# A change to a kernel

A Trainium2 kernel in raw Bass. Each change is traced through the code before it is run; then its result is given, and at the end why.

## The kernel

This version passes the check below. Parts that the changes do not touch are left out, as marked.

~~~python
from contextlib import ExitStack
import concourse.bass as bass
from concourse import mybir
FP32 = mybir.dt.float32
INT32 = mybir.dt.int32
INT16 = mybir.dt.int16
BF16 = mybir.dt.bfloat16
ALU = mybir.AluOpType
ACT = mybir.ActivationFunctionType
AX = mybir.AxisListType
P = 128
TILES = 8
SLOTS = 5
RING = 3
WIN = 72
SLIM = 40
SLIM_ROUNDS = 19
FAR = 2.0 ** 50
NEG = -1e30
SLOPE = 0.2
# ... lines 21 to 26 left out
def gnn(nc, x, src, dst, edge_attr, w0, att_src, att_dst, bias0, w_pre, b_pre, w1, b1, w2, b2, out):
    N, D = x.shape
    E = src.shape[0]
    GE = P * TILES
    GROUPS = -(-E // GE)
    ROUNDS = (GROUPS - 1) // SLOTS
    LAST = GROUPS - 1
    LAST_E = E - LAST * GE
    LAST_T = next(t for t in range(1, TILES + 1) if LAST_E % t == 0 and LAST_E // t <= P)
    assert LAST == ROUNDS * SLOTS and LAST_T == TILES // 2
    D1 = D + 1
# ... lines 38 to 43 left out
    NP = CHUNKS * CN
# ... lines 45 to 50 left out
    MB = 3
# ... lines 52 to 62 left out
    MAXW = -(-(N - 1) // SLIM)
    BITS = N.bit_length()
    ctx = ExitStack()
    with ctx:
        def sb(name, shape, dt=FP32):
            return ctx.enter_context(nc.sbuf_tensor(name, shape, dt))
        def sem(name):
            return ctx.enter_context(nc.semaphore(name))
# ... lines 71 to 74 left out
        iota = sb("iota", [P, NP], mybir.dt.int16)
        node = sb("node", [P, 2 * NP])
        adst, peak = node[:, 0:NP], node[:, NP:2 * NP]
        acc = sb("acc", [D1, NP])
        x1 = sb("x1", [P, NP // P, D2])
        src_i = sb("src_i", [P, SLOTS, TILES], INT32)
        src_last = sb("src_last", [P, LAST_T], INT32)
        src_next = sb("src_next", [P, SLOTS, TILES], INT32)
        dst_i = sb("dst_i", [P, SLOTS, TILES], INT32)
        rows = sb("rows", [P, SLOTS, TILES * D2])
# ... lines 85 to 94 stand in the diff
        fade = sb("fade", [D1, SLOTS, WIN])
        fade_x = sb("fade_x", [D1, WIN])
        onehot_x = sb("onehot_x", [P, TILES * WIN])
        no_node = sb("no_node", [P, TILES], INT32)
        far_dst = sb("far_dst", [P, SLOTS, TILES])
        ident = sb("ident", [P, P])
        ones = sb("ones", [P, P])
        zeros = sb("zeros", [P, P])
# ... lines 103 to 128 left out
        mv = sb("mv", [P, 1, 2 * CB])
        var = sb("var", [P, 2, CB])
        rstd = sb("rstd", [P, 1, CB])
        newton = sb("newton", [P, CB])
# ... lines 133 to 138 stand in the diff
        more = sb("more", [TG, 2, MAXW])
        extra = sb("extra", [TG, 2])
        line = sb("line", [1, 2, GROUPS])
        upto = sb("upto", [1, GROUPS])
        run = sb("run", [1, GROUPS])
        win_tab = sb("win_tab", [1, 3, GROUPS + 1], INT32)
# ... lines 145 to 170 left out
        pair = ctx.enter_context(nc.psum_tensor("pair", [P, 2, 512], FP32))
        bank = [ctx.enter_context(nc.psum_tensor(f"bank{i}", [P, 512], FP32)) if i not in (3, 4) else pair[:, i - 3, :]
# ... lines 173 to 225 left out
        class Edge:
            def __init__(self, n):
                self.src = sems(f"e{n}_src", SLOTS)
                self.dst = sems(f"e{n}_dst", SLOTS)
                self.attr = sems(f"e{n}_attr", SLOTS)
                self.rows = sems(f"e{n}_rows", SLOTS)
                self.free = sem(f"e{n}_free")
                self.pad = sem(f"e{n}_pad")
                self.acc = sem(f"e{n}_acc")
                self.v = sem(f"e{n}_v")
        class Top:
            def __init__(self, n):
                self.top = sem(f"{n}_top")
                self.topt = sem(f"{n}_topt")
                self.away = sem(f"{n}_away")
                self.diag = sem(f"{n}_diag")
                self.topb = sem(f"{n}_topb")
                self.score = sem(f"{n}_score")
                self.slope = sem(f"{n}_slope")
                self.given = sem(f"{n}_given")
                self.shift = sem(f"{n}_shift")
                self.newp = sem(f"{n}_newp")
                self.newpb = sem(f"{n}_newpb")
# ... lines 249 to 261 left out
        e0, e1 = Edge(0), Edge(1)
        t0, tx = Top("t0"), Top("tx")
        x0_acc, x1_acc = sem("x0_acc"), sem("x1_acc")
        x0_v, x1_v = sem("x0_v"), sem("x1_v")
        e0_far = sem("e0_far")
        e0_part = sem("e0_part")
        e0_score = sem("e0_score")
# ... lines 269 to 274 stand in the diff
            return pair[:, 0:n // (TILES // 2), 0:TILES // 2 * w].rearrange("p h (j n) -> p h j n", n=w)
        p_node, p_node2 = bank[6], bank[7]
        p_half, p_half2, p_half3 = (bank[6], bank[7]), (bank[5], bank[2]), (bank[0], bank[1])
        p_line = bank[7][0:1, 0:2 * GROUPS]
        p_begun = bank[7][0:2 * MCHUNKS, 2 * GROUPS:2 * GROUPS + TG]
        p_since = bank[7][0:1, 0:2 * MCHUNKS]
        p_acc1, px_acc1 = bank[6][0:D, MN:MN + WIN], bank[6][0:D, 0:WIN]
# ... lines 282 to 291 left out
        def tiles_of(g):
            return LAST_T if g is LAST else TILES
        def wide(t, w, n=TILES):
            return t[:, 0:n * w].rearrange("p (j n) -> p j n", j=n)
        def over_tiles(t, w, n=TILES):
            return t[:, None, :].broadcast_to([P, n, w])
        def over_window(t, w, n=TILES):
            return t[:, 0:n, None].broadcast_to([P, n, w])
        def by_half(t, w, n=TILES):
            return t[:, 0:n * w].rearrange("p (h j n) -> p h j n", j=TILES // 2, n=w)
# ... lines 302 to 305 left out
        def first(it):
            return isinstance(it, int) and it == 0
        def second(it):
            return isinstance(it, int) and it == 1
        def x_here(eng, c):
            for i, (a, b) in enumerate(parts):
                if a <= c < b:
                    eng.wait_ge(s_x[i], 16)
            if c == CHUNKS - 1:
                eng.wait_ge(s_x[-1], 16)
        def groups(eng, body, after_round=None, alone=0):
            def one(it, w, then):
                for u in range(SLOTS):
                    body(it * SLOTS + u, it, u, (w,) * (SLOTS - u) + (then,) * (u + 1))
                if after_round:
                    after_round(it)
            for it in range(alone):
                one(it, SLIM, SLIM)
            with eng.Fori(alone, SLIM_ROUNDS - 1) as it:
                one(it, SLIM, SLIM)
            one(SLIM_ROUNDS - 1, SLIM, WIN)
            with eng.Fori(SLIM_ROUNDS, ROUNDS - 1) as it:
# ... lines 328 to 333 stand in the diff
        def due_chunks(eng, k):
            return eng.value_load(due_tab[0:1, bass.ds(k, 1)], min_val=0, max_val=(MCHUNKS + 1) * DUE)
        def due(eng, k, body, packed=None):
            if packed is None:
                packed = due_chunks(eng, k)
            with eng.If((packed & (DUE - 1)) > 0):
                if eng not in due_regs:
                    due_regs[eng] = eng.alloc_register("due"), eng.alloc_register("chunk")
                n_reg, chunk_reg = due_regs[eng]
                eng.reg_alu(n_reg, packed, DUE - 1, ALU.bitwise_and)
                eng.reg_alu(chunk_reg, packed, DUE.bit_length() - 1, ALU.logical_shift_right)
                with eng.Fori(0, eng.snap(n_reg, min_val=0, max_val=MCHUNKS)):
                    body(eng.snap(chunk_reg, min_val=0, max_val=MCHUNKS - 1))
                    eng.reg_add(chunk_reg, chunk_reg, 1)
        def rest(eng, body, last, packed=None):
# ... lines 349 to 380 left out
        class Steps:
            def __init__(self, eng, s, base, most):
                self.eng, self.s, self.base, self.n, self.most = eng, s, base, 0, most
            def step(self, ins):
                self.n += 1
                assert self.n <= self.most
# ... lines 387 to 392 stand in the diff
            def done(self):
                assert self.n == self.most
        block = ctx.enter_context(nc.Block())
        @block.sync
        def _(sp):
            def indices(to, of, u, landed):
                sp.dma_start(to[:, u, :], of[u * GE:(u + 1) * GE].rearrange("(p j) -> p j", j=TILES)).then_inc(landed, 16)
# ... lines 400 to 413 left out
            for u in range(SLOTS):
                sp.wait_ge(e0.src[u], 16)
                sp.dma_start(src_next[:, u, :],
                             src[(SLOTS + u) * GE:(SLOTS + u + 1) * GE].rearrange("(p j) -> p j", j=TILES))\
                    .then_inc(e0.src[u], 16)
            sp.dma_start(w_prex[0:D, :], w_pre).then_inc(s_w, 16)
            sp.dma_start(w_prex[D:D1, :], b_pre.rearrange("(a d) -> a d", a=1)).then_inc(s_w, 16)
# ... lines 421 to 424 left out
            sp.dma_start(w0x[D:D1, 0:D], bias0.rearrange("(a d) -> a d", a=1)).then_inc(s_w, 16)
            sp.wait_ge(s_fill, 2)
            sp.dma_start(acc[D:D1, :].rearrange("o (a b) -> o a b", b=P), ones[0:NP // P, :]).then_inc(s_w, 16)
# ... lines 428 to 434 left out
                sp.wait_ge(a_row, CHUNKS)
                sp.dma_start(table0[(CHUNKS - 1) * CN:N, :], x1[0:LAST_N, (CHUNKS - 1) * CB, :]).then_inc(a_st, 16)
            def load_edges(e, attrs):
# ... lines 438 to 444 stand in the diff
                        sp.dma_start(dst_i[:, u, :], no_node[:, :]).then_inc(e.pad, 16)
                        sp.wait_ge(e.pad, 16)
                    elif attrs or not second(it):
                        sp.dma_start(src_i[0:m, u, 0:t], src[bass.ds(g * GE, n)].rearrange("(p j) -> p j", j=t))\
                            .then_inc(e.src[u], 16)
                    sp.dma_start(dst_i[0:m, u, 0:t], dst[bass.ds(g * GE, n)].rearrange("(p j) -> p j", j=t))\
                        .then_inc(e.dst[u], 16)
                    if attrs:
                        sp.dma_start(attr[0:m, u, 0:t * D],
                                     edge_attr[bass.ds(g * GE, n), :].rearrange("(p j) d -> p (j d)", j=t))\
                            .then_inc(e.attr[u], 16)
                return body
            def load_booked(g, u):
                cut = P * (TILES - 1)
                sp.wait_ge(e1.free, g + 1)
                sp.dma_start(src_i[:, u, 0:TILES - 1], src[bass.ds(g * GE, cut)].rearrange("(p j) -> p j", j=TILES - 1))\
                    .then_inc(e1.src[u], 16)
                sp.dma_start(dst_i[:, u, 0:TILES - 1], dst[bass.ds(g * GE, cut)].rearrange("(p j) -> p j", j=TILES - 1))\
                    .then_inc(e1.dst[u], 16)
                sp.dma_start(dst_i[:, u, TILES - 1:TILES], dst[bass.ds(g * GE + cut, P)].rearrange("(p j) -> p j", j=1))\
                    .then_inc(e1.dst[u], 16)
                sp.dma_start(attr[:, u, 0:(TILES - 1) * D],
                             edge_attr[bass.ds(g * GE, cut), :].rearrange("(p j) d -> p (j d)", j=TILES - 1))\
                    .then_inc(e1.attr[u], 16)
                sp.dma_start(attr[:, u, (TILES - 1) * D:TILES * D], edge_attr[bass.ds(g * GE + cut, P), :])\
                    .then_inc(e1.attr[u], 16)
            def load_booked_src(it):
                sp.wait_ge(g_src16, it + 1)
                for k in range(BOOKED):
                    at = ((it + (it is not ROUNDS - 1)) * SLOTS + k) * GE + P * (TILES - 1)
# ... lines 475 to 513 left out
            sp.wait_ge(e0.free, GROUPS + SLOTS)
# ... lines 515 to 520 left out
        def _(pool):
            pool.memset(ident[:, :], 0.0).then_inc(s_const, 1)
# ... lines 523 to 527 left out
            pool.iota(steps_i[:, 0, :], pattern=[[SLIM, MAXW]], base=SLIM, channel_multiplier=0)
            pool.iota(steps_i[:, 1, :], pattern=[[WIN, MAXW]], base=WIN, channel_multiplier=0).then_inc(s_const, 1)
            pool.iota(key_i[:, :], pattern=[[P, NB]], base=0, channel_multiplier=1)
            pool.iota(iota[:, 0:CN], pattern=[[1, CN]], base=0, channel_multiplier=0).then_inc(s_const, 1)
            pool.wait_ge(s_const, 4)
            def gather(e, table, width):
# ... lines 534 to 540 stand in the diff
                                .then_inc(e.rows[u], 16)
                        return
                    pool.wait_ge(e.src[u], 16 * (it + 1))
                    pool.sem_inc(g_go, 1)
                    if e is e0 and first(it):
# ... lines 546 to 569 left out
        def _(act):
# ... lines 571 to 590 left out
            def turned(c, u, r):
                act.wait_ge(a_t, c + 1)
                act.activation(acc[0:D, columns(c)], bank[6][0:D, :], ACT.Copy).then_inc(a_tc, 1)
            def columns0(c, u, r):
                act.wait_ge(a_col, c + 1)
                act.activation(adst[:, columns(c)], bank[u][:, :], ACT.Copy)
                act.activation(zcol[:, u, :], bank[3 + u][:, :], ACT.Copy, scale=SLOPE).then_inc(a_colc, 1)
            act.sem_inc(a_tc, 1)
            every_chunk((1, turned), (0, columns0))
            act_lo = [act.alloc_register(f"window{u}") for u in range(SLOTS)]
            def away(g, it, u, w):
                first = act.value_load(win_tab[0:1, 0, bass.ds(g, 1)], min_val=0, max_val=(MAXW + 1) << BITS)
                act.reg_alu(act_lo[u], first, (1 << BITS) - 1, ALU.bitwise_and)
                lo = act.snap(act_lo[u], min_val=0, max_val=N - 1)
# ... lines 605 to 612 stand in the diff
                lo = act.snap(act_lo[u], min_val=0, max_val=N - 1)
                act.wait_ge(t0.shift, g + 1)
                act.activation(p_dst[:, 0:w], adst[:, bass.ds(lo, w)], ACT.Copy)
                if first(it):
                    act.wait_ge(e0_score, g + 1)
# ... lines 618 to 648 stand in the diff
                act.activation(unused[:, k:k + 1], zeros[0:1, 0:1], f)
            def middle(c, blocks=MB):
                table_for(ACT.Tanh, 0)
                act.wait_ge(m_rden, c + 1)
                for b in range(blocks):
                    last = act.activation(rowu[:, 0, b * D:(b + 1) * D], p_node[:, b * D1:b * D1 + D], ACT.Tanh,
                                          scale=rden[:, 0, b:b + 1])
# ... lines 656 to 662 left out
                act.activation(colw[0:D, 0, 0:blocks * P], p_node2[0:D, 0:blocks * P], ACT.Copy).then_inc(m_colw, 1)
                act.wait_ge(m_colw, c + 1)
                act.activation(acc[0:D, nodes(c, blocks)], colw[0:D, 0, 0:blocks * P], ACT.Copy).then_inc(m_acc, 1)
# ... lines 666 to 677 left out
            def middle_last(c):
                table_for(ACT.Tanh, 0)
                for k, (a, b) in enumerate(HALVES):
                    act.wait_ge(m_rden, c + 1 + k)
                    for i in range(a, b):
                        last = act.activation(rowu[:, 0, i * D:(i + 1) * D],
                                              p_half[k][:, (i - a) * D1:(i - a) * D1 + D], ACT.Tanh,
                                              scale=rden[:, 0, i:i + 1])
# ... lines 686 to 689 left out
                for k, (a, b) in enumerate(HALVES):
                    act.wait_ge(m_x1t, c + 1 + k)
                    act.activation(colw[0:D, 0, cols((a, b))], p_half[k][0:D, 0:HALF * P], ACT.Copy).then_inc(m_colw, 1)
# ... lines 693 to 701 left out
                act.activation(acc[0:D, nodes(c, REST_B)], colw[0:D, 0, 0:REST_B * P], ACT.Copy).then_inc(m_acc, 1)
                act.activation(x1[:, bass.ds(c * MB, REST_B), 0:D], by_block(xs[:, 0, :]), ACT.Copy)
            act.sem_inc(t0.w, 1)
            act.sem_inc(m_st, 16)
            act.sem_inc(f_st, 16)
# ... lines 707 to 714 stand in the diff
            groups(act, weights, middle_due, alone=2)
            rest(act, middle, middle_last)
            def final(c, blocks=MB):
# ... lines 718 to 746 left out
            def feed(g, it, u):
                act.wait_ge(e1_msg, g + 1)
                act.wait_ge(e1.dst[u], loaded1(it, u))
                act.activation(p_dst1, dst_i[:, u, :], ACT.Copy)
                act.wait_ge(e1.attr[u], loaded1(it, u))
                act.activation(p_attr, attr[:, u, :], ACT.Copy).then_inc(e1_fed, 1)
# ... lines 753 to 758 left out
            def ahead(g, it, u, ws):
                if first(it):
                    if u == 0:
                        shorten_src(it)
                    for c in MARKED[u]:
                        act.wait_ge(h_in[min(c, ERA - 2)], 16 if c < ERA - 2 else 48)
                        act.activation(tab[:, piece(c), 0, :], h32[:, piece(c), :], ACT.Copy).then_inc(h_hi, 1)
                        act.wait_ge(h_rest, c + 1)
                        act.activation(tab[:, piece(c), 1, :], h32[:, piece(c), :], ACT.Copy).then_inc(h_mid, 1)
# ... lines 768 to 773 left out
            act.sem_inc(e1_msg, 1)
            act.sem_inc(g_src16, 1)
# ... lines 776 to 781 left out
        def _(pe):
# ... lines 783 to 785 left out
            pe.transpose(bank[7][0:D, 0:D], w0x[0:D, 0:D], ident[0:D, 0:D]).then_inc(s_prep, 1)
            pe.wait_ge(s_prepc, 1)
            pe.matmul(bank[7][0:D, 128:130], w0t[:, :], att[:, :], start=True, stop=True).then_inc(s_prep, 1)
            pe.wait_ge(s_prepc, 2)
            pe.matmul(bank[7][:, 256:256 + D], att_wide[:, :], w0t[:, :], start=True, stop=True).then_inc(s_prep, 1)
# ... lines 791 to 797 left out
            def by_column(c, u, r):
# ... lines 799 to 802 left out
                pe.matmul(bank[3 + u][:, :], w0both[:, :], xt, start=True, stop=True).then_inc(a_col, 1)
            def lines(c, u, r):
                if c == AT_LINES:
                    pe.wait_ge(s_tab0, 1)
                    for k, n in enumerate(TAB_G):
                        pe.matmul(p_line[:, k * SLIM_G:k * SLIM_G + n], low[:, k:k + 1], ident[0:TG, 0:n],
                                  start=True, stop=True)
                        pe.matmul(p_line[:, GROUPS + k * SLIM_G:GROUPS + k * SLIM_G + n], extra[:, k:k + 1],
                                  ident[0:TG, 0:n], start=True, stop=True)
                    pe.transpose(p_begun, begun[:, :, :].rearrange("p c k -> p (c k)"), ident[0:TG, 0:TG])\
                        .then_inc(s_line, 1)
                if c == AT_WINDOWS + 1:
                    pe.wait_ge(s_begun, 1)
                    pe.matmul(p_since, begun_col[:, :], ident[0:2 * MCHUNKS, 0:2 * MCHUNKS], start=True, stop=True)\
# ... lines 817 to 829 stand in the diff
                                     start=j == 0, stop=j == most - 1)
# ... lines 831 to 854 stand in the diff
                    last = pe.matmul(p_node[:, b * D1:(b + 1) * D1], colv[:, 0, b * P:(b + 1) * P], w0x[:, :],
                                     start=True, stop=True)
                last.then_inc(m_t, 1)
                pe.wait_ge(m_x1, c + 1)
                for b in range(blocks):
                    last = pe.transpose(p_node2[0:D, b * P:(b + 1) * P], xs[:, 0, b * D:(b + 1) * D], ident[:, :])
                last.then_inc(m_x1t, 1)
                pe.wait_ge(m_colw, c + 1)
                for b in range(blocks):
                    last = pe.matmul(p_node2[:, b * D:(b + 1) * D], colw[:, 0, b * P:(b + 1) * P], w_prex[:, :],
# ... lines 865 to 872 stand in the diff
            def middle_last(c):
                for k, (a, b) in enumerate(HALVES):
                    pe.wait_ge(m_col, c + 1 + k)
                    for i in range(a, b):
                        last = pe.matmul(p_half[k][:, (i - a) * D1:(i - a + 1) * D1], colv[:, 0, i * P:(i + 1) * P],
# ... lines 878 to 894 left out
            pe.matmul(p_acc1, zeros[:, 0:D], zeros[:, 0:WIN], start=True, stop=True).then_inc(e1.acc, 1)
# ... lines 896 to 923 left out
            def gather_sum(g, it, u, ws):
# ... lines 925 to 935 left out
                with pe.If(further > 0):
                    before = pe.value_load(win_tab[0:1, 2, bass.ds(g, 1)], min_val=0, max_val=GROUPS * MAXW)
# ... lines 938 to 948 left out
            def final_last(c):
                for k, half in enumerate(HALVES):
                    if k == 0:
                        pe.wait_ge(f_var, c + 1)
                    pe.matmul(p_half[k][0:D, 0:HALF * P], w1s[:, :],
                              acc[0:D, c * MN + half[0] * P:c * MN + half[1] * P], start=True, stop=True).then_inc(f_y1, 1)
# ... lines 955 to 966 left out
        def _(v):
            v.sem_inc(e0.free, SLOTS - 1)
            v.sem_inc(e1.free, SLOTS - 1)
            v.sem_inc(a_peak, RING)
# ... lines 971 to 981 left out
            v.memset(w0x[0:D, D:D1], 0.0).then_inc(s_fill, 1)
# ... lines 983 to 987 left out
            v.tensor_copy(w0t[:, :], bank[7][0:D, 0:D]).then_inc(s_prepc, 1)
            v.wait_ge(s_prep, 2)
            v.tensor_copy(w0att[:, :], bank[7][0:D, 128:130]).then_inc(s_prepc, 1)
# ... lines 991 to 994 left out
            v.tensor_copy(w0src[:, :], bank[7][:, 256:256 + D]).then_inc(s_prepc, 1)
            v.wait_ge(s_prepc, 3)
            def rows_made(c, u, r):
                x_here(v, c)
                chunk = x1[:, bass.ds(c * CB, CB), :]
                v.tensor_tensor(by_block(rowu[:, u, :]), chunk[:, :, 0:D],
# ... lines 1001 to 1007 stand in the diff
                    .then_inc(e0_part, 1)
                v.wait_ge(e0_part, u + 1)
                v.tensor_reduce(rows0(u, 0)[:, :, D1], spare, AX.X, ALU.add).then_inc(e0_score, 1)
            def spans():
# ... lines 1012 to 1014 left out
                v.tensor_reduce(high[:, :], dsts[:, :, :], AX.X, ALU.max).then_inc(s_v, 1)
                v.wait_ge(s_v, 1)
                v.tensor_tensor(high[:, :], high[:, :], low[:, :], ALU.subtract).then_inc(s_v, 1)
# ... lines 1018 to 1025 left out
                v.tensor_reduce(extra[:, :], more[:, :, :], AX.X, ALU.add).then_inc(s_tab0, 1)
            def peaks(c, u, r):
                v.wait_ge(a_colc, c + 1)
                v.tensor_tensor(peak[:, columns(c)], bank[3 + u][:, :], zcol[:, u, :], ALU.max).then_inc(a_peak, 1)
# ... lines 1030 to 1032 left out
            def windows_made():
# ... lines 1034 to 1039 left out
                v.tensor_tensor_scan(upto[:, :], run[:, :], line[:, 1, :], 0.0, ALU.mult, ALU.add).then_inc(s_v, 1)
                v.wait_ge(s_v, 5)
                v.tensor_tensor(win_tab[:, 2, 0:GROUPS], upto[:, :], line[:, 1, :], ALU.subtract).then_inc(s_tab, 1)
            def due_made():
                v.wait_ge(s_since, 1)
                v.wait_ge(s_const, 5)
                v.tensor_reduce(since[:, :], p_since.rearrange("p (c k) -> p c k", k=2), AX.X, ALU.max).then_inc(s_v, 1)
# ... lines 1047 to 1053 left out
                v.tensor_reduce(ready_n[:, 1:ROUNDS + 1], ready[:, :, :], AX.X, ALU.add).then_inc(s_v, 1)
                v.wait_ge(s_v, 8)
                v.scalar_tensor_tensor(due_tab[:, :], ready_n[:, 0:ROUNDS + 1], DUE - 1.0, ready_n[:, 1:ROUNDS + 2],
                                       ALU.mult, ALU.add).then_inc(s_tab, 1)
# ... lines 1058 to 1079 left out
            def window(u, name):
                if u == 0:
                    windows["before"] = v.snap(prev_reg, min_val=0, max_val=N - 1)
                    windows["now"] = v.snap(now_reg, min_val=0, max_val=(MAXW + 1) << BITS)
                now = windows["now"]
                lo_reg, further_reg = v.alloc_register(f"lo_{name}"), v.alloc_register(f"further_{name}")
                v.reg_alu(lo_reg, now, (1 << BITS) - 1, ALU.bitwise_and)
                v.reg_alu(further_reg, now, BITS, ALU.logical_shift_right)
# ... lines 1088 to 1147 stand in the diff
                    with v.Fori(0, further) as k:
                        v.wait_ge(t0.w, g + 2)
                        v.wait_ge(e0.free, g + SLOTS)
                        v.reg_add(at_reg, at_reg, w)
                        at = v.snap(at_reg, min_val=0, max_val=N - 1)
# ... lines 1153 to 1167 stand in the diff
                        v.wait_ge(x0_acc, nx + 1)
# ... lines 1169 to 1174 stand in the diff
            def normed(st, y, blocks, made, rooted, n, to, given):
                for b in range(blocks):
                    last = v.bn_stats(bst[:, b, :], y[:, b, :])
                st.link(last)
                v.sem_inc(s_mark, 1)
# ... lines 1180 to 1182 left out
                here = slice(0, blocks)
                v.tensor_scalar(var[:, 0, here], mv[:, 0, :].rearrange("p (b k) -> p b k", k=2)[:, here, 1], EPS, None,
                                ALU.add).then_inc(made, 1)
# ... lines 1186 to 1195 left out
                last.then_inc(given, 1)
            def middle(c, blocks=MB):
                st = Steps(v, m_v, c * 8, 8)
                v.tensor_copy(colv[:, 0, 0:blocks * P], acc[:, nodes(c, blocks)]).then_inc(m_col, 1)
# ... lines 1200 to 1212 left out
            def normed_last(st, y, made, rooted, n, to, given):
# ... lines 1214 to 1216 left out
                v.tensor_scalar(var[:, 0, :], mv[:, 0, :].rearrange("p (b k) -> p b k", k=2)[:, :, 1], EPS, None,
                                ALU.add).then_inc(made, 1)
# ... lines 1219 to 1223 left out
                for half in HALVES:
# ... lines 1225 to 1227 left out
                    last.then_inc(given, 1)
            def middle_last(c):
# ... lines 1230 to 1239 left out
                for k, (a, b) in enumerate(HALVES):
                    v.wait_ge(m_th, c + 1 + k)
                    st.link(v.tensor_tensor(y[:, a:b, :], y[:, a:b, :], x1[:, c * MB + a:c * MB + b, 0:D], ALU.add))
                    st.link(stats(y, (a, b)))
                normed_last(st, y, m_var, m_dev, c + 1, by_block(xs[:, 0, :]), m_x1)
                st.done()
            def middle_due(it):
# ... lines 1247 to 1256 stand in the diff
            v.wait_ge(e0.free, GROUPS + SLOTS)
            rest(v, middle, middle_last, left)
            v.memset(h32[:, FULL, :], 0.0)
            v.memset(src_all[:, BOOKED * P:HC], 0).then_inc(h_zero, 1)
            v.wait_ge(m_acc, MCHUNKS + 1)
            v.sem_inc(g_done, 1)
            v.sem_inc(g_out, 1)
            v.sem_inc(f_var, 1)
# ... lines 1265 to 1274 left out
            def split_and_mark(it, c):
                v.wait_ge(h_hi, c + 1)
                v.tensor_tensor(h32[:, piece(c), :], h32[:, piece(c), :], tab[:, piece(c), 0, :], ALU.subtract).then_inc(h_rest, 1)
                marks(it, c)
                v.wait_ge(h_mid, c + 1)
                v.tensor_tensor(tab[:, piece(c), 2, :], h32[:, piece(c), :], tab[:, piece(c), 1, :], ALU.subtract).then_inc(h_tab, 1)
# ... lines 1281 to 1285 left out
            def marked(g, it, u, lo, w):
                v.wait_ge(e1_fed, g + 1)
                v.tensor_tensor(wide(onehot[:, u, :], w), over_window(p_dst1, w),
                                over_tiles(iota[:, bass.ds(lo, w)], w), ALU.is_equal).then_inc(e1_hot, 1)
            def multiplied(it, u, tiles):
                v.wait_ge(e1.rows[u], gathered1(it, u))
                return v.tensor_tensor(rows[:, u, 0:tiles * D], rows[:, u, 0:tiles * D], p_attr[:, 0:tiles * D], ALU.mult)
            def multiplied_fetched(it, u):
                v.wait_ge(g_out, it * 2 + (u > 0))
                at = slice((TILES - 1) * D, TILES * D)
                return v.tensor_tensor(rows[:, u, at], got[:, u, :], p_attr[:, at], ALU.mult)
            def added(g, prev, w):
                v.wait_ge(e1.acc, g + 1)
                here = bass.ds(prev, w)
                v.tensor_tensor(acc[0:D, here], acc[0:D, here], p_acc1[:, 0:w], ALU.add).then_inc(e1.free, 1)
            def message(g, it, u, ws):
                w = ws[0]
                lo, further, prev = window(u, "1_" + named(it, u, ws))
# ... lines 1304 to 1317 left out
                with v.If(further > 0):
                    before = v.value_load(win_tab[0:1, 2, bass.ds(g, 1)], min_val=0, max_val=GROUPS * MAXW)
                    v.reg_mov(at_reg, lo)
                    with v.Fori(0, further) as k:
                        v.reg_add(at_reg, at_reg, w)
                        at = v.snap(at_reg, min_val=0, max_val=N - 1)
# ... lines 1324 to 1360 left out
            prev = groups(v, message, final_due, alone=1)
# ... lines 1362 to 1401 left out
~~~

## The check

Each version is built for the chip and then run in the instruction-level simulator with its race detector on. The run must end, and the outputs must be finite and agree with the reference within bounds. A version can fail by a data race, a semaphore race, a deadlock, NaN or inf, wrong values, a read of memory that it has not written, or a refusal by the build. The simulator fills memory that was never written with NaN and refuses most reads of bytes that still belong to an earlier tile.

## Change 1, to the kernel above

~~~diff
--- before.py
+++ after.py
@@ -85,10 +85,11 @@
         attr = sb("attr", [P, SLOTS, TILES * D])
         onehot = sb("onehot", [P, SLOTS, TILES * WIN])
         other = sb("other", [P, TILES * WIN])
-        score = sb("score", [P, TILES * WIN])
+        further_score = sb("further_score", [P, TILES * WIN])
         top = sb("top", [P, WIN])
         top_col = sb("top_col", [WIN, 1])
         top_diag = sb("top_diag", [WIN, WIN])
+        further_diag = sb("further_diag", [WIN, WIN])
         cand = sb("cand", [P, WIN])
         newp = sb("newp", [P, WIN])
         drop = sb("drop", [D1, WIN])
@@ -133,6 +134,9 @@
         unused = sb("unused", [1, 4])
         dsts = attr[0:TG, :, :].rearrange("p s n -> p (s n)")[:, 0:2 * GE].bitcast(INT32)\
             .rearrange("p (k e) -> p k e", k=2)
+        score = attr[:, :, :].rearrange("p s n -> p (s n)")[:, 0:SLOTS * TILES * WIN].rearrange("p (u n) -> p u n", u=SLOTS)
+        further_other = attr[:, SLOTS - 1, 0:TILES * WIN]
+        assert SLOTS * TILES * WIN <= (SLOTS - 1) * TILES * D
         low = sb("low", [TG, 2])
         high = sb("high", [TG, 2])
         steps_i = sb("steps_i", [TG, 2, MAXW], INT32)
@@ -269,6 +273,7 @@
         e1_hot, e1_msg, x1_hot = sem("e1_hot"), sem("e1_msg"), sem("x1_hot")
         e1_fed = sem("e1_fed")
         p_top, p_topb, p_newp = bank[0][0:WIN, 0:P], bank[1][:, 0:WIN], bank[1][:, P:P + WIN]
+        px_topb = bank[1][:, 2 * P:2 * P + WIN]
         p_acc0, px_acc0 = bank[2][0:D1, 0:WIN], bank[2][0:D1, P:P + WIN]
         p_src, p_dst = bank[5][:, 0:TILES], bank[5][:, P:P + WIN]
         def p_slope(w, n=TILES):
@@ -328,6 +333,10 @@
                 one(it, WIN, WIN)
             one(ROUNDS - 1, WIN, WIN)
             return body(LAST, ROUNDS, 0, (WIN,))
+        def later(g, it, u, k):
+            if it is ROUNDS or (it is ROUNDS - 1 and u + k > SLOTS):
+                return None
+            return g + k, it + (u + k) // SLOTS, (u + k) % SLOTS
         def named(it, u, ws):
             return f"{u}_{ws[0]}_{isinstance(it, int)}_{it is ROUNDS}_{first(it)}_{second(it)}"
         due_regs = {}
@@ -387,6 +396,9 @@
                 ins.then_inc(self.s, 1)
             def wait(self, n=None):
                 self.eng.wait_ge(self.s, self.base + (n or self.n))
+            def skip(self):
+                self.n += 1
+                self.eng.sem_inc(self.s, 1)
             def link(self, ins):
                 self.step(ins)
                 self.wait()
@@ -438,7 +450,7 @@
                 def body(g, it, u, ws):
                     n, t = (LAST_E, LAST_T) if g is LAST else (GE, TILES)
                     m = n // t
-                    sp.wait_ge(e.free, g + 1)
+                    sp.wait_ge(e0.acc if e is e0 else e1.free, g + 1)
                     if first(it) and not attrs:
                         return
                     if g is LAST:
@@ -534,7 +546,7 @@
                 def body(g, it, u, ws):
                     if g is LAST:
                         pool.wait_ge(s_last, 16)
-                        pool.wait_ge(e.free, LAST + 1)
+                        pool.wait_ge(e0.acc if e is e0 else e1.free, LAST + 1)
                         for j in range(LAST_T):
                             pool.indirect_dma_start(rows[:, u, j * width:(j + 1) * width], None, table,
                                                     bass.IndirectOffsetOnAxis(ap=src_last[:, j:j + 1], axis=0))\
@@ -605,8 +617,9 @@
                 act.wait_ge(e0.dst[u], 16 * (it + 1))
                 act.activation(far_dst[:, u, :], dst_i[:, u, :], ACT.Copy, scale=-FAR).then_inc(e0_far, 1)
                 act.wait_ge(e0_far, g + 1)
+                act.wait_ge(t0.shift, g + 1)
                 for j in range(tiles_of(g)):
-                    last = act.activation(wide(onehot[:, u, :], w)[:, j, :], iota[:, bass.ds(lo, w)], ACT.Square,
+                    last = act.activation(wide(other, w)[:, j, :], iota[:, bass.ds(lo, w)], ACT.Square,
                                           scale=FAR, bias=far_dst[:, u, j:j + 1])
                 last.then_inc(t0.away, 1)
             def given(g, it, u, w):
@@ -618,31 +631,29 @@
                 else:
                     act.wait_ge(e0.rows[u], gathered(g, it))
                 act.activation(p_src, rows0(u, it)[:, :, D1], ACT.Copy).then_inc(t0.given, 1)
+            def sloped(g, it, u, w):
+                act.wait_ge(t0.shift, g + 2)
+                act.activation(p_slope(w, tiles_of(g)), by_half(score[:, u, :], w, tiles_of(g)), ACT.Copy, scale=SLOPE)\
+                    .then_inc(t0.slope, 1)
             def weights(g, it, u, ws):
                 w = ws[0]
-                if g is not LAST and u > 0:
-                    away(g + 1, it + (u + 1) // SLOTS, (u + 1) % SLOTS, ws[1])
-                act.wait_ge(t0.shift, g + 2)
-                act.activation(p_slope(w, tiles_of(g)), by_half(score[:, :], w, tiles_of(g)), ACT.Copy, scale=SLOPE).then_inc(t0.slope, 1)
                 act.wait_ge(t0.newp, g + 1)
                 act.activation(p_newp[:, 0:w], newp[:, 0:w], ACT.Copy).then_inc(t0.newpb, 1)
-                if g is not LAST:
-                    if u < SLOTS - 1:
-                        given(g + 1, it, u + 1, ws[1])
-                    else:
-                        given(g + 1, it + 1, 0, ws[1])
                 act.wait_ge(t0.score, g + 1)
                 act.activation(fade[:, u, 0:w], drop[:, 0:w], ACT.Exp)
-                act.activation(onehot[:, u, 0:tiles_of(g) * w], score[:, 0:tiles_of(g) * w], ACT.Exp).then_inc(t0.w, 1)
+                act.activation(onehot[:, u, 0:tiles_of(g) * w], score[:, u, 0:tiles_of(g) * w], ACT.Exp).then_inc(t0.w, 1)
                 further = act.value_load(win_tab[0:1, 1, bass.ds(g, 1)], min_val=0, max_val=MAXW)
                 with act.If(further > 0):
                     before = act.value_load(win_tab[0:1, 2, bass.ds(g, 1)], min_val=0, max_val=GROUPS * MAXW)
                     with act.Fori(0, further) as k:
                         act.wait_ge(tx.score, before + k + 1)
                         act.activation(fade_x[:, 0:w], drop[:, 0:w], ACT.Exp)
-                        act.activation(onehot_x[:, 0:TILES * w], score[:, 0:TILES * w], ACT.Exp).then_inc(tx.w, 1)
-                if u == SLOTS - 1 and it is not ROUNDS - 1:
-                    away(g + 2, it + 1, 1, ws[2])
+                        act.activation(onehot_x[:, 0:TILES * w], further_score[:, 0:TILES * w], ACT.Exp).then_inc(tx.w, 1)
+                if later(g, it, u, 2):
+                    given(*later(g, it, u, 2), ws[2])
+                    sloped(*later(g, it, u, 2), ws[2])
+                if later(g, it, u, 3):
+                    away(*later(g, it, u, 3), ws[3])
             act.wait_ge(s_const, 5)
             act.wait_ge(s_tab, 2)
             def table_for(f, k):
@@ -707,8 +718,10 @@
             act.sem_inc(t0.shift, 1)
             away(0, 0, 0, SLIM)
             act.wait_ge(a_peak, CHUNKS + RING)
-            given(0, 0, 0, SLIM)
-            away(1, 0, 1, SLIM)
+            for u in range(2):
+                given(u, 0, u, SLIM)
+                sloped(u, 0, u, SLIM)
+                away(u + 1, 0, u + 1, SLIM)
             def middle_due(it):
                 due(act, it, middle)
                 table_for(ACT.Exp, 3)
@@ -817,13 +830,15 @@
                         .then_inc(s_since, 1)
             every_chunk((1, turn), (0, by_column), (0, lines))
             pe.wait_ge(a_peak, CHUNKS + RING)
+            pe.sem_inc(e0.acc, SLOTS - 1)
             pe.matmul(p_acc0, zeros[:, 0:D1], zeros[:, 0:WIN], start=True, stop=True).then_inc(e0.acc, 1)
             pe.wait_ge(s_tab, 2)
-            def spread_top(t, n, w):
+            def turn_top(t, n):
                 pe.wait_ge(t.top, n)
                 pe.transpose(p_top, top[:, :], ident[:, :]).then_inc(t.topt, 1)
+            def spread_top(t, n, w, diag, to):
                 pe.wait_ge(t.diag, n)
-                pe.matmul(p_topb[:, 0:w], ones[0:w, :], top_diag[0:w, 0:w], start=True, stop=True).then_inc(t.topb, 1)
+                pe.matmul(to[:, 0:w], ones[0:w, :], diag[0:w, 0:w], start=True, stop=True).then_inc(t.topb, 1)
             def window_sum(total, weights, it, u, tiles, w, most=TILES):
                 for j in tiles:
                     last = pe.matmul(total[:, 0:w], rows0(u, it)[:, j, 0:D1], wide(weights, w)[:, j, :],
@@ -831,24 +846,24 @@
                 return last
             def attend(g, it, u, ws):
                 w = ws[0]
+                if later(g, it, u, 1):
+                    spread_top(t0, g + 2, ws[1], top_diag, p_topb)
                 further = pe.value_load(win_tab[0:1, 1, bass.ds(g, 1)], min_val=0, max_val=MAXW)
                 with pe.If(further > 0):
                     before = pe.value_load(win_tab[0:1, 2, bass.ds(g, 1)], min_val=0, max_val=GROUPS * MAXW)
                     with pe.Fori(0, further) as k:
-                        spread_top(tx, before + k + 1, w)
+                        turn_top(tx, before + k + 1)
+                        spread_top(tx, before + k + 1, w, further_diag, px_topb)
                         pe.wait_ge(tx.w, before + k + 1)
                         window_sum(px_acc0, onehot_x[:, :], it, u, range(TILES), w).then_inc(x0_acc, 1)
                         pe.wait_ge(x0_v, (before + k + 1) * 11)
                 pe.wait_ge(t0.w, g + 2)
                 pe.wait_ge(e0.free, g + SLOTS)
-                if g is LAST:
-                    window_sum(p_acc0, onehot[:, u, :], it, u, range(LAST_T), w, LAST_T).then_inc(e0.acc, 1)
-                    return
-                window_sum(p_acc0, onehot[:, u, :], it, u, range(TILES // 2), w)
-                if u == SLOTS - 1:
-                    due(pe, it, middle)
-                spread_top(t0, g + 2, ws[1])
-                window_sum(p_acc0, onehot[:, u, :], it, u, range(TILES // 2, TILES), w).then_inc(e0.acc, 1)
+                window_sum(p_acc0, onehot[:, u, :], it, u, range(tiles_of(g)), w, tiles_of(g)).then_inc(e0.acc, 1)
+                if later(g, it, u, 2):
+                    turn_top(t0, g + 3)
+            def middle_due(it):
+                due(pe, it, middle)
             def middle(c, blocks=MB):
                 pe.wait_ge(m_col, c + 1)
                 for b in range(blocks):
@@ -865,8 +880,10 @@
                                      start=True, stop=True)
                 last.then_inc(m_h, 1)
             pe.wait_ge(s_w, 16 * 8)
-            spread_top(t0, 1, SLIM)
-            groups(pe, attend, alone=2)
+            turn_top(t0, 1)
+            spread_top(t0, 1, SLIM, top_diag, p_topb)
+            turn_top(t0, 2)
+            groups(pe, attend, middle_due, alone=2)
             def unread(n):
                 for _ in range(n):
                     pe.matmul(bank[0][:, 0:P], ident[:, :], ones[:, 0:P], start=True, stop=True)
@@ -1001,7 +1018,7 @@
                                 w0src[:, None, :].broadcast_to([P, CB, D]), ALU.mult).then_inc(a_v, 1)
                 v.wait_ge(a_v, c + 1)
                 v.tensor_reduce(chunk[:, :, D1], by_block(rowu[:, u, :]), AX.X, ALU.add).then_inc(a_row, 1)
-            spare = attr[:, 3, :].rearrange("p (j d) -> p j d", j=TILES)
+            spare = attr[:, SLOTS - 1, :].rearrange("p (j d) -> p j d", j=TILES)
             def score_column(u):
                 v.wait_ge(e0.rows[u], 16 * TILES)
                 v.tensor_tensor(spare, rows0(u, 0)[:, :, 0:D], w0src[:, None, :].broadcast_to([P, TILES, D]), ALU.mult)\
@@ -1088,60 +1105,73 @@
                 lo = v.snap(lo_reg, True, min_val=0, max_val=N - 1)
                 further = v.snap(further_reg, True, min_val=0, max_val=MAXW)
                 return lo, further, windows["before"]
-            def scores(st, lo, it, u, w):
-                st.link(v.tensor_tensor(wide(other, w), over_window(dst_i[:, u, :], w),
+            def further_scores(st, lo, it, u, w):
+                st.link(v.tensor_tensor(wide(further_other, w), over_window(dst_i[:, u, :], w),
                                         over_tiles(iota[:, bass.ds(lo, w)], w), ALU.not_equal))
-                st.link(v.scalar_tensor_tensor(wide(other, w), wide(other, w), NEG,
+                st.link(v.scalar_tensor_tensor(wide(further_other, w), wide(further_other, w), NEG,
                                                over_window(rows0(u, it)[:, :, D1], w), ALU.mult, ALU.add))
-            def largest(t, w, n=TILES):
-                v.tensor_reduce(top[:, 0:w], other[:, 0:n * w].rearrange("p (j n) -> p n j", j=n), AX.X, ALU.max)\
+            def largest(t, of, w, n=TILES):
+                v.tensor_reduce(top[:, 0:w], of[:, 0:n * w].rearrange("p (j n) -> p n j", j=n), AX.X, ALU.max)\
                     .then_inc(t.top, 1)
-            def shift(st, lo, w):
-                st.step(v.tensor_tensor(wide(score, w), wide(other, w), over_tiles(adst[:, bass.ds(lo, w)], w), ALU.add))
-            def top_node(st, t, n, w):
+            def further_shift(st, lo, w):
+                st.step(v.tensor_tensor(wide(further_score, w), wide(further_other, w), over_tiles(adst[:, bass.ds(lo, w)], w),
+                                        ALU.add))
+            def top_node(st, t, n, w, diag):
                 v.wait_ge(t.topt, n)
                 st.link(v.tensor_reduce(top_col[0:w, :], p_top[0:w, :], AX.X, ALU.max))
-                v.tensor_scalar(top_diag[0:w, 0:w], ident[0:w, 0:w], top_col[0:w, 0:1], None, ALU.mult)\
+                v.tensor_scalar(diag[0:w, 0:w], ident[0:w, 0:w], top_col[0:w, 0:1], None, ALU.mult)\
                     .then_inc(t.diag, 1)
-            def candidate(st, t, n, here, w):
+            def candidate(st, t, n, here, w, spread):
                 v.wait_ge(t.topb, n)
-                st.link(v.tensor_tensor(cand[:, 0:w], p_topb[:, 0:w], adst[:, here], ALU.add))
+                st.link(v.tensor_tensor(cand[:, 0:w], spread[:, 0:w], adst[:, here], ALU.add))
                 st.link(v.scalar_tensor_tensor(cand[:, 0:w], cand[:, 0:w], SLOPE, cand[:, 0:w], ALU.mult, ALU.max))
+            def started(st, g, it, u, w):
+                v.wait_ge(t0.away, g + 1)
+                v.wait_ge(t0.given, g + 1)
+                n = tiles_of(g)
+                st.link(v.scalar_tensor_tensor(wide(other, w, n), wide(other, w, n), -1.0,
+                                               over_window(p_src, w, n), ALU.mult, ALU.add))
+                largest(t0, other, w, n)
+                v.tensor_tensor(wide(score[:, u, :], w, n), wide(other, w, n), over_tiles(p_dst[:, 0:w], w, n), ALU.add)\
+                    .then_inc(t0.shift, 1)
+            def bent(st, g, it, u, w):
+                n = tiles_of(g)
+                v.wait_ge(t0.slope, g + 1)
+                st.step(v.tensor_tensor(by_half(score[:, u, :], w, n), by_half(score[:, u, :], w, n), p_slope(w, n), ALU.max))
             STEPS0 = 8
+            AHEAD0 = 4
             STEPSX = 11
             def attend(g, it, u, ws):
                 w = ws[0]
                 lo, further, prev = window(u, "0_" + named(it, u, ws))
-                st = Steps(v, e0.v, g * STEPS0, STEPS0)
-                v.wait_ge(t0.away, g + 1)
-                v.wait_ge(t0.given, g + 1)
+                st = Steps(v, e0.v, AHEAD0 + g * STEPS0, STEPS0)
                 here = bass.ds(lo, w)
                 n = tiles_of(g)
-                st.link(v.scalar_tensor_tensor(wide(other, w, n), wide(onehot[:, u, :], w, n), -1.0,
-                                               over_window(p_src, w, n), ALU.mult, ALU.add))
-                largest(t0, w, n)
+                candidate(st, t0, g + 1, here, w, p_topb)
+                v.tensor_tensor(newp[:, 0:w], cand[:, 0:w], peak[:, here], ALU.max).then_inc(t0.newp, 1)
                 after = None if g is LAST else load_window(g + 1)
+                v.wait_ge(t0.newp, g + 1)
                 v.wait_ge(t0.w, g + 1)
-                v.tensor_tensor(wide(score, w, n), wide(other, w, n), over_tiles(p_dst[:, 0:w], w, n), ALU.add)\
-                    .then_inc(t0.shift, 1)
-                if first(it) and u < SLOTS - 1:
-                    score_column(u + 1)
-                top_node(st, t0, g + 1, w)
-                v.wait_ge(t0.slope, g + 1)
-                st.step(v.tensor_tensor(by_half(score, w, n), by_half(score, w, n), p_slope(w, n), ALU.max))
-                candidate(st, t0, g + 1, here, w)
-                v.tensor_tensor(newp[:, 0:w], cand[:, 0:w], peak[:, here], ALU.max).then_inc(t0.newp, 1)
-                v.wait_ge(t0.newp, g + 1)
                 st.step(v.tensor_tensor(drop[:, 0:w], peak[0:D1, here], newp[0:D1, 0:w], ALU.subtract))
+                if later(g, it, u, 1):
+                    bent(st, *later(g, it, u, 1), ws[1])
+                else:
+                    st.skip()
+                v.wait_ge(t0.newpb, g + 1)
+                v.tensor_tensor(wide(score[:, u, :], w, n), wide(score[:, u, :], w, n), over_tiles(p_newp[:, 0:w], w, n),
+                                ALU.subtract).then_inc(t0.score, 1)
+                st.wait()
+                st.step(v.tensor_tensor(peak[:, here], cand[:, 0:w], peak[:, here], ALU.max))
                 before_here = bass.ds(prev, w)
+                v.wait_ge(e0.free, g + SLOTS - 1)
                 st.link(v.tensor_tensor(acc[:, before_here], acc[:, before_here], fade[:, (u - 1) % SLOTS, 0:w], ALU.mult))
-                v.wait_ge(e0.acc, g + 1)
-                v.tensor_tensor(acc[:, before_here], acc[:, before_here], p_acc0[:, 0:w], ALU.add).then_inc(e0.free, 1)
-                v.wait_ge(t0.newpb, g + 1)
-                v.tensor_tensor(wide(score, w, n), wide(score, w, n), over_tiles(p_newp[:, 0:w], w, n), ALU.subtract)\
-                    .then_inc(t0.score, 1)
-                st.step(v.tensor_tensor(peak[:, here], cand[:, 0:w], peak[:, here], ALU.max))
-                st.done()
+                v.wait_ge(e0.acc, g + SLOTS)
+                v.tensor_tensor(acc[:, before_here], acc[:, before_here], p_acc0[:, 0:w], ALU.add)\
+                    .then_inc(e0.free, 1)
+                if later(g, it, u, 1):
+                    top_node(st, t0, g + 2, ws[1], top_diag)
+                else:
+                    st.skip()
                 with v.If(further > 0):
                     before = v.value_load(win_tab[0:1, 2, bass.ds(g, 1)], min_val=0, max_val=GROUPS * MAXW)
                     v.reg_mov(at_reg, lo)
@@ -1153,15 +1183,16 @@
                         nx = v.snap(before + k, min_val=0, max_val=GROUPS * MAXW)
                         there = bass.ds(at, w)
                         sx = Steps(v, x0_v, nx * STEPSX, STEPSX)
-                        scores(sx, at, it, u, w)
-                        largest(tx, w)
-                        shift(sx, at, w)
-                        top_node(sx, tx, nx + 1, w)
-                        v.scalar_tensor_tensor(wide(score, w), wide(score, w), SLOPE, wide(score, w), ALU.mult, ALU.max)
-                        candidate(sx, tx, nx + 1, there, w)
+                        further_scores(sx, at, it, u, w)
+                        largest(tx, further_other, w)
+                        further_shift(sx, at, w)
+                        top_node(sx, tx, nx + 1, w, further_diag)
+                        v.scalar_tensor_tensor(wide(further_score, w), wide(further_score, w), SLOPE, wide(further_score, w),
+                                               ALU.mult, ALU.max)
+                        candidate(sx, tx, nx + 1, there, w, px_topb)
                         sx.link(v.tensor_tensor(newp[:, 0:w], cand[:, 0:w], peak[:, there], ALU.max))
                         sx.step(v.tensor_tensor(drop[:, 0:w], peak[0:D1, there], newp[0:D1, 0:w], ALU.subtract))
-                        v.tensor_tensor(wide(score, w), wide(score, w), over_tiles(newp[:, 0:w], w),
+                        v.tensor_tensor(wide(further_score, w), wide(further_score, w), over_tiles(newp[:, 0:w], w),
                                         ALU.subtract).then_inc(tx.score, 1)
                         sx.wait()
                         sx.step(v.tensor_tensor(peak[:, there], cand[:, 0:w], peak[:, there], ALU.max))
@@ -1169,6 +1200,13 @@
                         sx.link(v.tensor_tensor(acc[:, there], acc[:, there], fade_x[:, 0:w], ALU.mult))
                         sx.link(v.tensor_tensor(acc[:, there], acc[:, there], px_acc0[:, 0:w], ALU.add))
                         sx.done()
+                if later(g, it, u, 2):
+                    if first(it) and u + 2 < SLOTS:
+                        score_column(u + 2)
+                    started(st, *later(g, it, u, 2), ws[2])
+                else:
+                    st.skip()
+                st.done()
                 if g is not LAST:
                     set_window(lo, after, (u + 1) % SLOTS)
                 return lo
@@ -1247,10 +1285,18 @@
                 v.wait_ge(e0.free, it * SLOTS + 2 * SLOTS - 1)
                 due(v, it, middle)
             v.wait_ge(s_w, 16 * 8)
+            ahead = Steps(v, e0.v, 0, AHEAD0)
+            started(ahead, 0, 0, 0, SLIM)
+            score_column(1)
+            bent(ahead, 0, 0, 0, SLIM)
+            top_node(ahead, t0, 1, SLIM, top_diag)
+            started(ahead, 1, 0, 1, SLIM)
+            ahead.done()
             set_window(0, load_window(0), 0)
             prev = groups(v, attend, middle_due, alone=2)
             left = due_chunks(v, ROUNDS)
-            v.wait_ge(e0.acc, GROUPS + 1)
+            v.wait_ge(e0.acc, GROUPS + SLOTS)
+            v.wait_ge(e0.free, GROUPS + SLOTS - 1)
             v.tensor_tensor(acc[:, bass.ds(prev, WIN)], acc[:, bass.ds(prev, WIN)], fade[:, 0, :], ALU.mult).then_inc(s_v, 1)
             v.wait_ge(s_v, 9)
             v.tensor_tensor(acc[:, bass.ds(prev, WIN)], acc[:, bass.ds(prev, WIN)], p_acc0, ALU.add).then_inc(e0.free, 1)
~~~

### Trace

1. Hunks in order.
- `score` leaves its tensor; `further_score` and `further_diag` are new.
- `score` becomes a per-slot view of `attr` columns 0 to 2880; `further_other` views `attr` slot 4.
- `px_topb` takes bank 1, columns 256 to 328.
- `later(g, it, u, k)` and `Steps.skip` are added.
- SP and Pool wait on `e0.acc` in place of `e0.free`.
- `away` waits on `t0.shift` and writes `other`.
- `sloped` is split out; `given` and `sloped` run two groups ahead, `away` three.
- PE pre-counts `e0.acc` by 4, splits `turn_top` from `spread_top`, and moves `middle` after the round.
- `spare` moves to `attr` slot 4.
- Vector gains `started`, `bent`, a prologue and a reordered `attend`.

2. Shapes and space. The passing `spare` reshapes one `attr` slot as TILES by D. The assert needs 2880 <= 32·D, so D >= 90. D is not printed. Four bounds come from passing lines. `acc` has D+1 partitions, so D <= 127. `p_node[:, b * D1:(b + 1) * D1]` needs 3·D1 <= 512. `p_attr` receives `attr[:, u, :]`, which is 8·D fp32 values per partition.

3. The alias `dsts` gives a lower bound: `2 * GE` = 2048 columns must fit in 40·D, so D >= 52. `multiplied` reads `p_attr[:, 0:tiles * D]` as a flat PSUM operand. One bank holds 512 fp32 values, which fits D = 64 exactly. The only two-bank tensor printed is `pair`, of shape [P, 2, 512]; flattened, it admits D up to 128. The definition of `p_attr` is left out, so this bound does not settle D.

4. More bounds. `pe.transpose(bank[7][0:D, 0:D], ...)` sits beside `bank[7][0:D, 128:130]`, which allows any D <= 128. `further_other = attr[:, SLOTS - 1, 0:TILES * WIN]` needs 576 <= 8·D, so D >= 72. With D = 64 both this slice and the assert fail at build: 2880 > 2048 and 576 > 512. With D = 96, 2880 <= 3072 and 576 <= 768 both hold. The printed lines allow 52 <= D <= 127, so the assert is left open. The remaining steps assume it holds, in which case `score` and slot 4 are disjoint.

5. `later` at the ends. For `it is ROUNDS - 1`, k = 2: u = 3 gives u+k = 5, so group LAST with `it` = ROUNDS and slot 0; u = 4 gives None. `ws` has 6 entries, and `ws[k]` switches to `then` at k = SLOTS − u, which is the round boundary. The computed `g + k` reaches `tiles_of`, which tests `g is LAST`. The passing code already passed `away(g + 1, ...)` for the last group, but Vector used the `LAST` object itself. If LAST is above 256, a computed integer is not the same object, and `started`, `bent`, `sloped` and `away` would use n = 8. `further_shift` aside, `started`, `bent`, `sloped` and `away` would agree at 8 tiles, `dst_i` slot 0 being padded by `no_node`. GROUPS is not printed; `SLIM_ROUNDS` = 19 gives at least 101.

6. Counts of `t0.shift`: 1 from Act, plus 1 per `started(g)`, so g+2 after `started(g)`. `away(g)` waits for g+1, which means `started(g-1)` is done, and with it the last read of `other`. `largest` carries only `t0.top`, but it precedes the shift instruction on the Vector queue. `given(g)` waits g+1 and `sloped(g)` waits g+2. Act order in the prologue: away0, given0, sloped0, away1, given1, sloped1, away2. Vector: started0, bent0, top_node1, started1. Each wait is met, and `ahead` counts link, step, link, link = 4 = AHEAD0.

7. Steps in `attend`: `candidate` 2, `drop` 1, `bent` 1, `peak` 1, `acc` multiply 1, `top_node` 1, `started` 1. The sum is 8. On the last groups `skip` is a sequencer increment. For LAST, the skip that replaces `bent` follows the `drop` step at once, and `st.wait()` waits for both counts, so the total needs both. The skip replacing `top_node` follows a linked step, and so does the last skip, which closes with no step outstanding.

8. PSUM bank 1: writer PE (`p_topb`), writer Act (`p_newp`), reader Vector. `spread_top(t0, g + 2)` waits for `t0.diag` >= g+2, raised in `attend(g)` after Vector read `p_topb` and issued the `p_newp` subtract, with linked waits in between. Act writes `p_newp(g+1)` after `t0.newp`, which follows `candidate(g+1)` and so the matmul. `px_topb` is written after `tx.diag`, and `spread_top` of t0 precedes it on PE. Vector reads `px_topb` after `tx.topb`. No two engines meet there.

9. `top` and `p_top`. `turn_top(t0, g + 3)` is issued at the end of PE `attend(g)`; `top_node(g+3)` in Vector `attend(g+1)` waits for it, and comes before both the further loop and `started(g+3)`, which overwrite `top`. That wait closes the reuse. PE writes `p_top` after `t0.top`, raised after the earlier `top_node` link.

10. The `pair` banks hold one `p_slope`. `sloped(g+2)` runs at the end of Act `weights(g)` after `t0.shift` >= g+4, raised by `started(g+2)`, which comes after `bent(g+1)` and its `st.wait()`. `bent(g+2)` precedes `started(g+3)`. This closes. Bank 5: `given(g+2)` waits shift g+3, after `started(g+1)` read it.

11. `drop` to Act. `fade` reads `drop` after `t0.score`, raised by the subtract two instructions after the `drop` write, with no `st.wait()` between; the passing version had a link there. The Vector queue is in order, which the Trainium skill (PSUM — Partial Sum Buffer) states as strict FIFO, so the later completion covers the earlier write. The passing Act pair `fade`, `onehot` signals the same way.

12. Slot reuse. `e0.acc` is 5 after the zero matmul and g+6 after `window_sum(g)`. SP loads group g at `e0.acc` >= g+1, which is `window_sum(g-5)` done. `dst_i` slot u is also read by `further_scores` of group g−5; PE waits for `x0_v` inside its loop before the main `window_sum`, so that read is over. Vector's `e0.acc` >= g+5 is `window_sum(g-1)`. `onehot` slot u is rewritten five groups later, after Vector has waited on that sum.

13. Cycles. PE `attend(g)` needs `e0.free` >= g+5 and `t0.diag` g+2, both from Vector `attend(g)`, which needs PE `attend(g-1)`. After a round, PE `middle` waits for Vector `middle`, which needs `e0.free` it·5+9, its own. Act reaches `middle_due` after `away(g+3)`, whose `dst_i` load needs `window_sum(g-2)`, already done. `given(g+2)` needs rows gated by `window_sum(g-3)`. No cycle forms.

14. Middle against PSUM and `acc`. `middle` uses banks 6 and 7. `middle_last` uses banks 0, 2, 5, 6 and 7 after `e0.free` reaches GROUPS+SLOTS. The new waits `v.wait_ge(e0.free, g + SLOTS - 1)` order the `acc` multiply after the previous add.

15. First use of aliases. `started(0)` writes `score` over the bytes of `dsts`, which Vector read in `spans`, linked by `s_v` long before. `score_column(0)` is in left-out lines. `score_column(1)` in the prologue waits `e0_part` >= 2 and feeds `given(1)`. In the further loop, `further_other` shares bytes with `spare` in round 0, on one engine, write after read, with linked steps in between.

16. Weighing. No count, bank or cycle fault follows from the printed lines. The open points are the assert on D and the `g is LAST` identity. The riskiest new access is Act writing `other` in `away`, closed by `act.wait_ge(t0.shift, g + 1)`. The forecast is a pass, with a data race the likeliest alternative.

Verdict before the run: it passes the check (chance of passing: 62 in 100).

### Result

The version passed the check. It also gave the right result on a Trainium2 chip.

## Why change 1 passed

A near version failed with a data race:

~~~text
PsumBankConflict: PSUM bank conflict (core 0): DVE READ(bank2) and the earlier PE WRITE(bank2) both use PSUM bank 4, partitions 0-31, and nothing orders them: the earlier instruction is PE instruction #2179 and engine DVE is only synchronized with PE instructions through #2175.
Prior Instruction I-8726 :  PE Matmult out=[dt.float32@bank2_set:[[512, 97], [1, 72]]] in=[dt.float32@onehot_set+216:[[2880, 128], [1, 72]], dt.float32@rows_set+294:[[3920, 128], [1, 97]]] start_tensor_calc=False stop_tensor_calc=True tile_size=(128, 128) tile_position=(0, 0)  update:S[e0_acc]++1
[cut]
~~~

From that version to this one (the hunks that bear on the fault; 2 others are left out):

~~~diff
--- before.py
+++ after.py
@@ -275,6 +275,5 @@
         p_top, p_topb, p_newp = bank[0][0:WIN, 0:P], bank[1][:, 0:WIN], bank[1][:, P:P + WIN]
         px_topb = bank[1][:, 2 * P:2 * P + WIN]
-        p_acc0 = [bank[2][0:D1, u * WIN:(u + 1) * WIN] for u in range(SLOTS)]
-        px_acc0 = bank[2][0:D1, SLOTS * WIN:(SLOTS + 1) * WIN]
+        p_acc0, px_acc0 = bank[2][0:D1, 0:WIN], bank[2][0:D1, P:P + WIN]
         p_src, p_dst = bank[5][:, 0:TILES], bank[5][:, P:P + WIN]
         def p_slope(w, n=TILES):
@@ -860,6 +859,6 @@
                         pe.wait_ge(x0_v, (before + k + 1) * 11)
                 pe.wait_ge(t0.w, g + 2)
-                pe.wait_ge(e0.free, g + 1)
-                window_sum(p_acc0[u], onehot[:, u, :], it, u, range(tiles_of(g)), w, tiles_of(g)).then_inc(e0.acc, 1)
+                pe.wait_ge(e0.free, g + SLOTS)
+                window_sum(p_acc0, onehot[:, u, :], it, u, range(tiles_of(g)), w, tiles_of(g)).then_inc(e0.acc, 1)
                 if later(g, it, u, 2):
                     turn_top(t0, g + 3)
@@ -1168,5 +1167,5 @@
                 st.link(v.tensor_tensor(acc[:, before_here], acc[:, before_here], fade[:, (u - 1) % SLOTS, 0:w], ALU.mult))
                 v.wait_ge(e0.acc, g + SLOTS)
-                v.tensor_tensor(acc[:, before_here], acc[:, before_here], p_acc0[(u - 1) % SLOTS][:, 0:w], ALU.add)\
+                v.tensor_tensor(acc[:, before_here], acc[:, before_here], p_acc0[:, 0:w], ALU.add)\
                     .then_inc(e0.free, 1)
                 if later(g, it, u, 1):
~~~

The fragile place is `bank[2]`, which PE writes in `window_sum` and Vector reads in the `acc` add. The Trainium skill (PSUM — Partial Sum Buffer) states that two engines on one bank × quadrant collide even at disjoint columns; the message applies the same rule.

`e0.free` starts at 4 and the add in Vector `attend(g)` raises it to g+5. So `pe.wait_ge(e0.free, g + SLOTS)`, which also guarded the passing kernel, holds `window_sum(g)` until that read ends. The next read waits for `e0.acc` >= g+6, the end of that sum.

The near version gave each slot its own columns and waited only for `g + 1`. Earlier groups stayed ordered, because `spread_top` waits on `t0.diag`, raised after the add. For `LAST`, `later` returns None and that wait is gone.

The message fits. I-8726 reads `onehot_set+216` (3·72) and `rows_set+294` (3·98): slot 0, tile 3, with `stop_tensor_calc=True`, the last of the four tiles of `LAST`. #2179 lies four past #2175. The DVE read is likely the add from `p_acc0[(u - 1) % SLOTS]`, slot 4, in `attend(LAST)`.

The trace in hindsight. Steps 6, 8 to 10, 12 and 13 carried the pass. Apart from `middle_last` in step 14, bank 2 was never checked as a bank: step 13 quoted `e0.free` >= g+5 only for cycles, and step 16 ranked `other` as riskiest, missing that this wait is the guard for `LAST`.

The message prints 97 partitions, so D = 96: 2880 <= 3072 and 576 <= 768, settling steps 2 to 4. The pass shows the `g is LAST` doubt of step 5 does no harm, without showing LAST's value. Step 15 rested on left-out lines (`score_column(0)`, the first lines of `spans`), as did step 13's gather gating.

To carry over. When a pipeline is reordered in raw Bass, list every PSUM bank with its writer and reader, and find the wait that separates them per bank × quadrant, since separate columns do not. Repeat the check for the last group, where skipped look-ahead calls drop waits that ordered the earlier groups.
